# A change to a kernel

A Trainium2 kernel in raw Bass. Each change is traced through the code before it is run; then its result is given, and at the end why.

## The inputs

From the reference program:

~~~python
kernel_name = 'mk_cond_seq_d4_seqx_r8_60dc20'
~~~

The reference program's inputs, by name, type and shape:

~~~text
x: float32 [32, 32, 128]
cond_1024: float32 [32, 128]
L0_cond_ln_g: float32 [128]
L0_cond_ln_b: float32 [128]
L0_cond_Wg: float32 [128, 128]
L0_cond_bg: float32 [128]
L0_cond_Wb: float32 [128, 128]
L0_cond_bb: float32 [128]
L0_cond_Wqkv: float32 [384, 128]
L0_cond_bqkv: float32 [384]
L0_cond_Wp: float32 [128, 128]
L0_cond_bp: float32 [128]
L0_cond_W1: float32 [512, 128]
L0_cond_b1: float32 [512]
L0_cond_W2: float32 [128, 512]
L0_cond_b2: float32 [128]
L1_cond_ln_g: float32 [128]
L1_cond_ln_b: float32 [128]
L1_cond_W1: float32 [128, 128]
L1_cond_b1: float32 [128]
L1_cond_W2: float32 [128, 4096]
L1_cond_b2: float32 [4096]
L2_cond_g1: float32 [1]
L2_cond_g2: float32 [1]
L2_cond_gq: float32 [1]
L2_cond_gk: float32 [1]
L2_cond_Wqkv: float32 [384, 128]
L2_cond_bqkv: float32 [384]
L2_cond_Wproj: float32 [128, 128]
L2_cond_bproj: float32 [128]
L2_cond_Wfc1: float32 [512, 128]
L2_cond_bfc1: float32 [512]
L2_cond_Wfc2: float32 [128, 512]
L2_cond_bfc2: float32 [128]
L2_cond_Wada: float32 [768, 128]
L2_cond_bada: float32 [768]
L3_cond_W_ada: float32 [128, 128]
L3_cond_b_ada: float32 [128]
L3_cond_ln1_g: float32 [128]
L3_cond_ln1_b: float32 [128]
L3_cond_Wqkv: float32 [3072, 128]
L3_cond_qn_g: float32 [64]
L3_cond_qn_b: float32 [64]
L3_cond_kn_g: float32 [64]
L3_cond_kn_b: float32 [64]
L3_cond_Wout: float32 [128, 1024]
L3_cond_mlp_g: float32 [128]
L3_cond_mlp_b: float32 [128]
L3_cond_Wgate: float32 [8, 128]
L3_cond_fc1s: float32 [8, 512, 128]
L3_cond_b1s: float32 [8, 512]
L3_cond_fc2s: float32 [8, 128, 512]
L3_cond_b2s: float32 [8, 128]
~~~

## The kernel

This version passes the check below. Parts that the changes do not touch are left out, as marked.

~~~python
import math
from contextlib import ExitStack
import numpy as np
import concourse.bass as bass
from concourse import mybir
# ... lines 6 to 11 stand in the diff
P = 128
B, N, D = 32, 32, 128
TOK = B * N
HALF = TOK // 2
NT = TOK // P
TH = NT // 2
# ... lines 18 to 23 left out
FF = 512
NC = FF // P
# ... lines 26 to 33 left out
E = 8
CAP = TOK // E
TE = NT * E
EPS = 1e-5
EPS_N = 1e-12
# ... lines 39 to 45 stand in the diff
       "l2_bfc1_0", "l2_bfc1_1", "l2_bfc1_2", "l2_bfc1_3",
       "l2_bada_0", "l2_bada_1", "l2_bada_2", "l2_bada_3", "l2_bada_4", "l2_bada_5",
       "l3_bada", "l3_ln1g", "l3_ln1b", "l3_qg", "l3_qb", "l3_kg", "l3_kb", "l3_mg", "l3_mb"]
VCOL = {n: i for i, n in enumerate(VEC)}
NV = len(VEC)
def build(nc, xT, condT, vec, w0, consts, w1, w2, w3, wm1, wm2, b1s, b2s, l1b2, cands, tril, out):
    ctx = ExitStack()
    with ctx:
        def sb(name, cols, dt=F32, parts=P):
            return ctx.enter_context(nc.sbuf_tensor(name, [parts, cols], dt))
        sems = {}
        def sem(name):
            if name not in sems:
                sems[name] = ctx.enter_context(nc.semaphore(name))
            return sems[name]
        PS = ctx.enter_context(nc.psum_tensor("PS", [P, 8, 512], F32))
        XA = sb("XA", TOK)
        XB = sb("XB", TOK)
# ... lines 64 to 68 left out
        W1B = sb("W1B", 4 * RANK)
        W2 = sb("W2", 3 * P + P + FF + FF + 6 * P)
        W3S = sb("W3S", P + 3 * W3 + W3 + E)
        FC1 = W1[:, P:P + E * FF]
        FC2 = sb("FC2", E * FF)
# ... lines 74 to 80 stand in the diff
        mean8 = CO[:, 3 * P:4 * P]
        iota1 = CO[:, 4 * P:5 * P]
        bmask = CO[:, 5 * P:5 * P + BH]
        hmask = CO[:, 5 * P + BH:5 * P + BH + NH]
        def vcol(name, a=0, b=P):
            return V[a:b, VCOL[name]:VCOL[name] + 1]
        WK = sb("WK", 4 * TOK)
        T_, SQ, RS, HN = (WK[:, i * TOK:(i + 1) * TOK] for i in range(4))
        QT = sb("QT", TOK)
        AR1 = sb("AR1", 8 * TOK)
        AR2 = sb("AR2", 8 * TOK)
        KBD = AR1[:, 0:2 * NH * P].rearrange("p (b h n) -> p b h n", b=2, h=NH)
        HID = AR1[:, 4 * TOK:8 * TOK].rearrange("p (c n) -> p c n", c=NC)
        QK3 = AR1[:, 4 * TOK:8 * TOK].rearrange("p (b s c n) -> p b s c n", b=2, s=2, c=C3)
        VBD = AR2[:, 0:NT * NH * BT * VW].rearrange("p (t h b d) -> p t h b d", t=NT, h=NH, b=BT)
        V3 = AR2[:, 5 * TOK:5 * TOK + 3 * W3].rearrange("p (b n) -> p b n", b=3)
# ... lines 97 to 105 left out
        OA = sb("OA", TOK)
# ... lines 107 to 120 left out
        SH3 = sb("SH3", B)
        BP = sb("BP", 4)
        WPC = sb("WPC", P)
        KM = sb("KM", 1)
        SQ3 = AR1[:, 0:TOK], AR1[:, TOK:2 * TOK]
# ... lines 126 to 132 stand in the diff
        G16 = PTB[:, 0:TOK]
        JK = PTB[:, TOK:TOK + TOK // 2].bitcast(BF16)
        GE = QT[0:TE, 0:6 * P]
        ONE = QT[0:TE, 6 * P:7 * P]
        SM = sb("SM", TE)
        CT = sb("CT", 8)
        CI = sb("CI", 4, I32)
        MS = sb("MS", 80)
        PRED = sb("PRED", 2, BF16)
# ... lines 142 to 149 stand in the diff
        XG = OA[:, :]
        def gates(hf):
            return GT[:, hf * TH * E:(hf + 1) * TH * E].rearrange("p (t e) -> p t e", e=E).unsqueeze(2).broadcast_to([P, TH, NCAND, E])
        def gx(hf):
            return RS[:, hf * HALF:(hf + 1) * HALF].rearrange("p (t c e) -> p t c e", c=NCAND, e=E)
        OUT = XB[:, :]
        def half(ap, hf):
            return ap[:, hf * HALF:(hf + 1) * HALF]
        def bview(ap):
            return ap.rearrange("p (b n) -> p b n", b=BH)
        def bb(ap, hf):
            return ap[:, hf * BH:(hf + 1) * BH].unsqueeze(2).broadcast_to([P, BH, N])
# ... lines 162 to 190 left out
        def _(sp):
            sp.dma_start(CD[:, :], condT).then_inc(sem("ld_first"), 16)
            sp.dma_start(V[:, :], vec).then_inc(sem("ld_first"), 16)
            sp.dma_start(CO[:, :], consts).then_inc(sem("ld_first"), 16)
            sp.dma_start(XA[:, :], xT).then_inc(sem("ld_x"), 16)
            sp.dma_start(W0[:, :], w0).then_inc(sem("ld_w0"), 16)
            sp.dma_start(W2[:, :], w2).then_inc(sem("ld_w2"), 16)
            sp.dma_start(W1[:, :], w1).then_inc(sem("ld_w1"), 16)
            sp.dma_start(W1B[:, :], l1b2).then_inc(sem("ld_w1"), 16)
            sp.dma_start(W3S[:, :], w3).then_inc(sem("ld_w3"), 16)
            sp.dma_start(FC2[:, :], wm2).then_inc(sem("ld_m"), 16)
            sp.dma_start(B1[:, :], b1s).then_inc(sem("ld_m"), 16)
            sp.dma_start(B2[:, :], b2s.partition_broadcast(P)).then_inc(sem("ld_m"), 16)
            sp.dma_start(CU[:, :], cands).then_inc(sem("ld_m"), 16)
# ... lines 205 to 210 stand in the diff
            sp.wait_ge(sem("stored"), 16 * NT)
        @block.gpsimd
        def _(pool):
            nc.gpsimd.memset(EPSC[:, 0:1], EPS).then_inc(sem("eps_set"), 1)
            nc.gpsimd.memset(EPSC[:, 1:2], 0.5 * math.log(LN_SCALE)).then_inc(sem("eps_set"), 1)
# ... lines 216 to 222 left out
            for n in range(2 * NT):
                for hf in range(2):
                    if n == NT:
                        pool.wait_ge(sem("h1"), hf + 1)
                        nc.gpsimd.tensor_tensor(bview(half(HN, hf)), bview(half(XB, hf)), bb(GB, hf), ALU.add).then_inc(sem("h1_shift"), 1)
                hf = n % NT // TH
                pool.wait_ge(sem("k_sb"), 2 * (n // NT) + hf + 1)
                if n >= 2:
                    pool.wait_ge(sem("scores"), n - 1)
                c = n % NT * P
                nc.gpsimd.tensor_tensor(KBD[:, n % 2, HA:NH, :], SQ[:, c:c + P].unsqueeze(1).broadcast_to([P, NH - HA, P]),
# ... lines 234 to 261 stand in the diff
            def conditioning():
                pe.wait_ge(sem("ld_first"), 48)
                pe.wait_ge(sem("ld_w0"), 16)
                mm(PS[:, 4, 0:P], W0[:, 0:P], CD[:, :], start=True, stop=True)
                mm(PS[:, 4, P:2 * P], W0[:, P:2 * P], CD[:, :], start=True, stop=True).then_inc(sem("c_gb"), 1)
# ... lines 267 to 273 left out
            def later_conditioning(s):
                if s == 0:
# ... lines 276 to 286 left out
                    mm(PS[:, 1, 3 * P + 1:3 * P + 2], W2[:, 3 * P:4 * P], vcol("l2_bv"), start=True, stop=True).then_inc(sem("c_bv"), 1)
# ... lines 288 to 306 left out
            def scores(n):
                c = n % NT * P
                pe.wait_ge(sem("q_sb"), n // TH + 1)
# ... lines 310 to 317 left out
            def weighted_values(n):
                pe.wait_ge(sem("pt"), n + 1)
                pe.wait_ge(sem("vbd"), 4 * (n // TH + 1))
# ... lines 321 to 328 left out
            def tail0(hf, j):
                p, q = tail_banks(0, hf)
                if j == 0:
# ... lines 332 to 334 left out
                    pe.wait_ge(sem("oT"), TH * (hf + 1))
# ... lines 336 to 345 left out
                elif j == 3:
                    pe.wait_ge(sem("y1m"), hf + 1)
                    mm(q, BTT[:, hf * P:(hf + 1) * P], half(T_, hf), start=True, stop=True).then_inc(sem("y2"), 1)
# ... lines 349 to 353 left out
                elif j == 5:
                    pe.wait_ge(sem("y3m"), hf + 1)
                    mm(q, BTT[:, (2 + hf) * P:(3 + hf) * P], half(T_, hf), start=False, stop=True).then_inc(sem("y4"), 1)
# ... lines 357 to 378 left out
            def tail2(hf, j):
                p, q = tail_banks(1, hf)
                if j == 0:
                    pe.wait_ge(sem("oT"), NT + TH * (hf + 1))
# ... lines 383 to 386 left out
                elif j in (2, 3):
                    pe.wait_ge(sem("hn"), 4 + hf + 1)
                    for c in ((0, 1) if j == 2 else (2, 3)):
                        if c >= 2:
                            pe.wait_ge(sem("hid"), NC * hf + c - 1)
                        mm(p if c % 2 == 0 else q, W2[:, 4 * P + c * P:4 * P + (c + 1) * P], half(HN, hf),
                           start=True, stop=True).then_inc(sem("fc1_ps"), 1)
                elif j == 4:
                    pe.wait_ge(sem("hid"), NC * hf + NC - 1)
                    for c in range(NC):
                        if c == NC - 1:
                            pe.wait_ge(sem("hid"), NC * hf + NC)
# ... lines 399 to 437 left out
            def queries(t):
                pe.wait_ge(sem("hn"), 6 + (1 if t < TH else 2))
# ... lines 440 to 463 left out
            def scores3(t):
# ... lines 465 to 468 left out
                if t >= 3:
                    pe.wait_ge(sem("tail_read"), t - 2)
# ... lines 471 to 480 left out
            def av3(t, rnd):
                if rnd == 0:
# ... lines 483 to 485 left out
                    else:
                        pe.wait_ge(sem("x3"), t)
                        pe.wait_ge(sem("tail_read"), t - 1)
# ... lines 489 to 501 left out
            def tail(t):
                pe.wait_ge(sem("x3"), t + 1)
                mm(PS[:, 6, 256:256 + E], XA[:, t * P:(t + 1) * P], W3S[:, P + 4 * W3:P + 4 * W3 + E], start=True, stop=True)
                pe.transpose(PS[:, 6, 384:512], XA[:, t * P:(t + 1) * P], ident).then_inc(sem("tail"), 1)
# ... lines 506 to 537 left out
            pe.wait_ge(sem("tail_read"), NT - 1)
            tail(NT - 1)
            pe.wait_ge(sem("gate"), 1)
            for t in range(NT):
                if t % TH == 0:
                    pe.wait_ge(sem("gate_x"), t // TH + 1)
                m = pe.transpose(PS[:, t // 4, (t % 4) * P:(t % 4 + 1) * P], RS[:, t * P:(t + 1) * P], ident)
            m.then_inc(sem("gate_t"), 1)
            pe.transpose(PS[0:TE, 2, 0:P], GT[:, :], ident).then_inc(sem("gate_t"), 1)
            pe.wait_ge(sem("cb"), 3)
            for i in range(DIG):
                pe.wait_ge(sem("pred"), i + 1)
                mm(PS[:, 3, 0:1], CB[:, 2 * P:3 * P], PRED[:, 0:1], start=True, stop=True).then_inc(sem("digit"), 1)
            pe.wait_ge(sem("prefix"), 2)
            ends = GE[:, 3 * P - 1:4 * P:P]
            mm(PS[0:TE, 3, 0:2], TRI[0:TE, 0:TE], ends, start=True, stop=True)
# ... lines 554 to 621 stand in the diff
                A(half(SQ, hf), centred_bank(k, hf), ACT.Square).then_inc(sem("squared"), 1)
            def norm_sq_of(x, hf, w, n_w):
                act.wait_ge(sem(w), n_w)
                A(half(SQ, hf), half(x, hf), ACT.Square).then_inc(sem("squared"), 1)
            def norm_rs(k, hf):
# ... lines 627 to 631 left out
            def exp_rows(n):
                act.wait_ge(sem("shifted"), n + 1)
                A(EXB[:, n % 2, :], EXB[:, n % 2, :], ACT.Exp).then_inc(sem("exped"), 1)
            def masked_keys(n):
                act.wait_ge(sem("k_sb"), n // TH + 1)
# ... lines 637 to 642 left out
            def values_out(a, hf, b_):
                act.wait_ge(sem("v_ps"), 2 * a + hf + 1)
                for b in range(BT):
                    r = slice(32 * b, 32 * b + 32)
                    A(VBD[r, hf * TH:(hf + 1) * TH, :, b, 0:HD],
                      PS[r, b_, :].rearrange("p (t h d) -> p t h d", t=TH, h=NH), ACT.Identity).then_inc(sem("vbd"), 1)
            def tail0(hf, j):
                p, q = tail_banks(0, hf)
                if j == 0:
                    act.wait_ge(sem("bias_centred"), 1)
                    act.wait_ge(sem("centred"), 2 + hf + 1)
                    A(half(SQ, hf), q, ACT.Square, bias=BP[:, 2:3]).then_inc(sem("squared"), 1)
# ... lines 655 to 658 left out
                elif j == 3:
                    act.wait_ge(sem("y2"), hf + 1)
                    A(half(RS, hf), q, ACT.Gelu).then_inc(sem("y2g"), 1)
                    nc.scalar.preload_act_table_set("natural_log_exp_and_others")
                elif j == 5:
                    act.wait_ge(sem("y4"), hf + 1)
                    A(half(SQ, hf), q, ACT.Square).then_inc(sem("squared"), 1)
                elif j == 6:
                    norm_rs(2, hf)
                elif j == 7:
                    act.wait_ge(sem("q_ps"), 2 + hf + 1)
                    A(half(SQ, hf), p, ACT.Square, bias=vcol("l2_bq")).then_inc(sem("q_sq"), 1)
                    A(half(QT, hf), p, ACT.Identity, bias=vcol("l2_bq")).then_inc(sem("qb"), 1)
                    act.wait_ge(sem("k_ps"), 2 + hf + 1)
                    A(half(XB, hf), q, ACT.Square, bias=vcol("l2_bk")).then_inc(sem("k_sq"), 1)
                    A(half(T_, hf), q, ACT.Identity, bias=vcol("l2_bk")).then_inc(sem("kb"), 1)
# ... lines 675 to 679 left out
            def tail2(hf, j):
# ... lines 681 to 687 left out
                elif j in (2, 3):
                    for c in ((0, 1) if j == 2 else (2, 3)):
                        act.wait_ge(sem("fc1_ps"), NC * hf + c + 1)
                        A(half(HID[:, c, :], hf), p if c % 2 == 0 else q, ACT.Gelu_apprx_tanh,
                          bias=vcol(f"l2_bfc1_{c}")).then_inc(sem("hid"), 1)
# ... lines 693 to 702 left out
            A(CN[:, 0:P], PS[:, 5, 0:P], ACT.Square).then_inc(sem("c_sq"), 1)
            A(CN[:, 5 * P:6 * P], CD[:, :], ACT.Exp, scale=-1.0).then_inc(sem("c_exp"), 1)
# ... lines 705 to 710 left out
            A(HC[:, :], PS[:, 5, 2 * P:3 * P], ACT.Gelu, bias=vcol("l1_b1")).then_inc(sem("c_gelu"), 1)
            nc.scalar.preload_act_table_set("natural_log_exp_and_others")
            for hf in range(2):
                act.wait_ge(sem("k_ps"), hf + 1)
                A(half(SQ, hf), bank(6 + hf), ACT.Identity, bias=vcol("l0_bk")).then_inc(sem("k_sb"), 1)
                act.wait_ge(sem("q_ps"), hf + 1)
                A(half(QT, hf), bank(4 + hf), ACT.Identity, bias=vcol("l0_bq")).then_inc(sem("q_sb"), 1)
# ... lines 718 to 721 left out
            def early(step):
# ... lines 723 to 731 left out
                if step == 5:
                    act.wait_ge(sem("low_t"), 1)
                    for i in range(2):
                        A(BTT[:, i * 256:(i + 1) * 256], PS[:, 2, i * 256:(i + 1) * 256], ACT.Identity).then_inc(sem("low_tsb"), 1)
# ... lines 736 to 743 left out
            def square3(t, s, nm):
# ... lines 745 to 747 left out
                A(SQ3[s].rearrange("p (k n) -> p k n", k=2), PS[:, 2 * s:2 * s + 2, :], ACT.Square).then_inc(sem(nm + "sq"), 1)
            def turned3(t, s, g, b_, nm, ks=(0, 1)):
                for k in ks:
                    act.wait_ge(sem(nm + "p"), 2 * t + k + 1)
                    A(QK3[:, t % 2, s, 4 * k:4 * k + 4, :].rearrange("p c n -> p (c n)"), bank(4 + k),
                      ACT.Identity, bias=vcol(b_), scale=vcol(g)).then_inc(sem(nm), 1)
            def exp3(t):
                act.wait_ge(sem("shifted3"), t + 1)
                A(EXB[:, 0, :], EXB[:, 0, :], ACT.Exp, scale=1.0 / math.sqrt(HD3)).then_inc(sem("exped3"), 1)
            def out3(t, rnd):
# ... lines 758 to 760 left out
                A(O3[:, 4 * rnd:4 * rnd + 4, :].rearrange("p (k c) n -> p k (c n)", k=2), PS[:, 6:8, 256:512],
                  ACT.Identity).then_inc(sem("o3"), 1)
            def rs3(t, s, nm):
                rsqrt(st[2 + s], st[s], nm + "sum", t + 1, 1.0 / HD3, eps, zero, nm + "rs", t + 1)
            def values3(t):
# ... lines 766 to 768 left out
                A(V3[:, t % 3, :].rearrange("p (k n) -> p k n", k=2), PS[:, 4:6, :], ACT.Identity).then_inc(sem("v3s"), 1)
# ... lines 770 to 803 left out
            A(GT[:, :], GT[:, :], ACT.Exp).then_inc(sem("g_exp"), 1)
            rsqrt(MS[:, 40:48], MS[:, 8:24].rearrange("p (t s) -> p t s", s=2)[:, :, 1], "mv", NT, 1.0, eps, zero, "m_rs", 1)
            act.wait_ge(sem("gate"), 1)
            act.wait_ge(sem("gate_x"), 1)
            A(gx(1), gates(1), ACT.Identity).then_inc(sem("gate_x"), 1)
            act.wait_ge(sem("gate_t"), 1)
            A(G16.rearrange("p (k n) -> p k n", k=2), PS[:, 0:2, :], ACT.Identity).then_inc(sem("g16"), 1)
# ... lines 811 to 833 stand in the diff
            TT, TS, STT = v.tensor_tensor, v.tensor_scalar, v.scalar_tensor_tensor
            done = [0]
            def then(ins):
                done[0] += 1
                ins.then_inc(sem("dve_step"), 1)
                dve.wait_ge(sem("dve_step"), done[0])
            def centred_times(k, hf):
                dve.wait_ge(sem("rstd"), 2 * k + hf + 1)
                then(TT(half(T_, hf), centred_bank(k, hf), half(RS, hf), ALU.mult))
            dve.wait_ge(sem("ld_first"), 48)
            dve.wait_ge(sem("c_gb"), 1)
            then(TS(GM[:, :], PS[:, 4, 0:B], vcol("l0_bg"), None, ALU.add))
            then(TS(GB[:, :], PS[:, 4, P:P + B], vcol("l0_bb"), None, ALU.add))
            TS(GG[:, :], GM[:, :], vcol("l0_lng"), None, ALU.mult).then_inc(sem("c_gb_used"), 1)
            then(STT(GB[:, :], GM[:, :], vcol("l0_lnb"), GB[:, :], ALU.mult, ALU.add))
            then(TT(KM[:, :], vcol("l2_gq"), vcol("l2_gk"), ALU.mult))
            then(TS(KM[:, :], KM[:, :], 1.0 / math.sqrt(HD), None, ALU.mult))
            dve.wait_ge(sem("c_exp"), 1)
            then(TS(CN[:, 5 * P:6 * P], CN[:, 5 * P:6 * P], 1.0, None, ALU.add))
# ... lines 853 to 856 left out
            TS(CN[:, 4 * P:5 * P], CN[:, 4 * P:5 * P], vcol("l1_lng"), vcol("l1_lnb"), ALU.mult, ALU.add).then_inc(sem("c_ln"), 1)
            for hf in range(2):
                centred_times(0, hf)
                then(TT(bview(half(T_, hf)), bview(half(T_, hf)), bb(GG, hf), ALU.mult))
                TT(bview(half(HN, hf)), bview(half(T_, hf)), bb(GB, hf), ALU.add).then_inc(sem("hn"), 1)
            def later_conditioning(s):
# ... lines 863 to 876 left out
                elif s <= 4:
                    w = s - 1
                    dve.wait_ge(sem("w_low"), w + 1)
                    TT(AW4[:, w, :, :].rearrange("p b r -> p r b"),
                       PS[:, (2, 3, 0, 1)[w], 0:RANK * B].rearrange("p (r b) -> p r b", r=RANK),
                       W1B[:, w * RANK:(w + 1) * RANK].unsqueeze(2).broadcast_to([P, RANK, B]), ALU.add).then_inc(sem("low_sb"), 1)
# ... lines 883 to 886 left out
            def shift(n):
# ... lines 888 to 891 left out
                TT(EXB[:, n % 2, :].rearrange("p (h n) -> p h n", n=N), sc, mx.unsqueeze(2).broadcast_to([P, NH, N]),
                   ALU.subtract).then_inc(sem("shifted"), 1)
# ... lines 894 to 908 left out
            def floor_norm(k, hf):
                dve.wait_ge(sem("meansq"), 2 * k + hf + 1)
                TS(half(RS, hf), ms_bank(k, hf), FLOOR / D, None, ALU.max).then_inc(sem("floored"), 1)
            def scaled_by(hf, x, scale):
                then(TT(bview(half(HN, hf)), bview(half(x, hf)), bb(ADA6[:, scale, :], hf), ALU.mult))
            def modulate(k, hf, shift_):
                dve.wait_ge(sem("rstd"), 2 * k + hf + 1)
                then(TT(half(HN, hf), half(HN, hf), half(RS, hf), ALU.mult))
                TT(bview(half(HN, hf)), bview(half(HN, hf)), bb(ADA6[:, shift_, :], hf), ALU.add).then_inc(sem("hn"), 1)
# ... lines 918 to 927 left out
            def tail0(hf, j):
                p, q = tail_banks(0, hf)
                if j == 0:
                    dve.wait_ge(sem("proj"), hf + 1)
                    STT(half(XB, hf), p, BP[:, 0:1], half(XA, hf), ALU.add, ALU.add).then_inc(sem("h1"), 1)
                    dve.wait_ge(sem("squared"), 2 + hf + 1)
                    then(STT(bview(half(T_, hf)), bview(q), BP[:, 2:3], bb(GG, hf), ALU.add, ALU.mult))
                elif j == 1:
# ... lines 936 to 938 left out
                    TT(half(XB, hf), half(HN, hf), half(T_, hf), ALU.add).then_inc(sem("x_done"), 1)
                elif j == 2:
                    dve.wait_ge(sem("y1"), hf + 1)
                    TT(bview(half(T_, hf)), bview(p), mk, ALU.mult).then_inc(sem("y1m"), 1)
                elif j == 4:
                    dve.wait_ge(sem("y3"), hf + 1)
                    TT(bview(half(T_, hf)), bview(p), mk, ALU.mult).then_inc(sem("y3m"), 1)
# ... lines 946 to 951 left out
                elif j == 8:
# ... lines 953 to 955 left out
                    TT(half(SQ, hf), half(T_, hf), half(XB, hf), ALU.mult).then_inc(sem("k_sb"), 1)
# ... lines 957 to 959 left out
            def tail2(hf, j):
                p, q = tail_banks(1, hf)
                if j == 0:
                    dve.wait_ge(sem("proj"), 2 + hf + 1)
                    then(STT(bview(half(T_, hf)), bview(p), BP[:, 1:2], bb(ADA6[:, 2, :], hf), ALU.add, ALU.mult))
                    TT(half(XB, hf), half(XA, hf), half(T_, hf), ALU.add).then_inc(sem("h1"), 1)
# ... lines 966 to 969 left out
                elif j == 4:
                    dve.wait_ge(sem("fc2_ps"), hf + 1)
                    then(STT(bview(half(T_, hf)), bview(p), vcol("l2_bfc2"), bb(ADA6[:, 5, :], hf), ALU.add, ALU.mult))
                    TT(half(XB, hf), half(XB, hf), half(T_, hf), ALU.add).then_inc(sem("x_done"), 1)
                elif j == 6:
                    centred_times(4, hf)
                    STT(bview(half(HN, hf)), bview(half(T_, hf)), vcol("l3_ln1g"), bb(SH3, hf), ALU.mult, ALU.add).then_inc(sem("hn"), 1)
            def centre_weights3(s):
# ... lines 978 to 982 left out
                TT(w, w, mean.unsqueeze(2).broadcast_to([P, H3, HD3]), ALU.subtract).then_inc(sem("w3c"), 1)
# ... lines 984 to 986 left out
            TS(WPC[:, :], W0[:, 5 * P:6 * P], BP[:, 3:4], None, ALU.subtract).then_inc(sem("wpc"), 1)
# ... lines 988 to 1005 left out
            def summed(s, nm, t):
                dve.wait_ge(sem(nm + "sq"), t + 1)
                v.tensor_reduce(st[s], SQ3[s].rearrange("p (h d) -> p h d", h=H3), AX_X, ALU.add).then_inc(sem(nm + "sum"), 1)
            def scaled(s, nm, t):
# ... lines 1010 to 1012 left out
                TT(QK3N[s].rearrange("p (h d) -> p h d", h=H3),
                   PS[:, 2 * s:2 * s + 2, :].rearrange("p k (h d) -> p (k h) d", d=HD3),
                   st[2 + s].unsqueeze(2).broadcast_to([P, H3, HD3]), ALU.mult).then_inc(sem(nm + "n"), 1)
# ... lines 1016 to 1018 left out
            def shift3(t):
# ... lines 1020 to 1022 left out
                TT(ex4, sc, MX[:, 0:H3].rearrange("p (u c) -> p u c", u=2).unsqueeze(3).broadcast_to([P, 2, C3, N]),
                   ALU.subtract).then_inc(sem("shifted3"), 1)
# ... lines 1025 to 1041 left out
            def resid3(t):
                dve.wait_ge(sem("out3"), t + 1)
                TT(XA[:, t * P:(t + 1) * P], PS[:, 7, 256:256 + P], XB[:, t * P:(t + 1) * P], ALU.add).then_inc(sem("x3"), 1)
            def tail(t):
                dve.wait_ge(sem("tail"), t + 1)
                v.tensor_copy(LG[:, t * E:(t + 1) * E], PS[:, 6, 256:256 + E])
                v.tensor_copy(XT[:, t, :], PS[:, 6, 384:512]).then_inc(sem("tail_read"), 1)
                dve.wait_ge(sem("tail_read"), t + 1)
# ... lines 1050 to 1080 left out
            g3 = GT[:, :].rearrange("p (t e) -> p t e", e=E)
            dve.wait_ge(sem("mv"), NT)
            then(v.tensor_reduce(MS[:, 0:NT], lg, AX_X, ALU.max))
            TT(g3, lg, MS[:, 0:NT].unsqueeze(2).broadcast_to([P, NT, E]), ALU.subtract).then_inc(sem("g_shift"), 1)
            for i, src in enumerate((ident, iota1, TRI[:, 2 * TE:2 * TE + P])):
                if i == 2:
                    dve.wait_ge(sem("ld_m"), 96)
                v.tensor_copy(CB[:, i * P:(i + 1) * P], src).then_inc(sem("cb"), 1)
# ... lines 1089 to 1091 left out
            TT(g3, g3, MS[:, 32:40].unsqueeze(2).broadcast_to([P, NT, E]), ALU.mult).then_inc(sem("gate"), 1)
            dve.wait_ge(sem("gate"), 1)
# ... lines 1094 to 1105 left out
            for i in range(DIG):
                then(TS(JK, G16, cand.bitcast(F32), None, ALU.is_ge, ALU.add, accum_out=CT[:, 0:1]))
                TS(PRED[:, 0:1], CT[:, 0:1], float(CAP), None, ALU.is_ge).then_inc(sem("pred"), 1)
                dve.wait_ge(sem("digit"), i + 1)
                then(TS(dig, PS[:, 3, 0:1], float(1 << (28 - 4 * i)), None, ALU.mult))
# ... lines 1111 to 1114 left out
            thf = thr[0:TE, :].bitcast(F32)
            TS(eq, ge, thf, None, ALU.is_equal)
            then(TS(gt, ge, thf, None, ALU.is_gt))
            v.tensor_tensor_scan(pq, ONE, eq, 0.0, ALU.mult, ALU.add).then_inc(sem("prefix"), 1)
            v.tensor_tensor_scan(pg, ONE, gt, 0.0, ALU.mult, ALU.add).then_inc(sem("prefix"), 1)
            dve.wait_ge(sem("offsets"), 1)
            then(v.tensor_copy(CT[0:TE, 4:8], PS[0:TE, 3, 0:4]))
            then(TT(CT[0:TE, 5:6], CT[0:TE, 5:6], CT[0:TE, 6:7], ALU.add))
            STT(gt, pg, CT[0:TE, 4:5], gt, ALU.add, ALU.mult)
            then(STT(eq, pq, CT[0:TE, 5:6], eq, ALU.add, ALU.mult))
            TT(sl, gt, eq, ALU.add).then_inc(sem("slots"), 1)
            dve.wait_ge(sem("slots_t"), 1)
            then(v.tensor_copy(SM[:, :], PS[:, 3, 0:TE]))
            def onehot(e):
# ... lines 1129 to 1136 stand in the diff
                    dve.wait_ge(sem("e_fc1"), e + 1)
                    if e >= 2:
                        dve.wait_ge(sem("e_fc2"), e - 1)
# ... lines 1140 to 1153 stand in the diff
                dve.wait_ge(sem("scattered"), 2 * (E - 1) + 1 + t // 4)
                TT(OUT[:, t * P:(t + 1) * P], PS[:, 6 + t // 4, (t % 4) * P:(t % 4 + 1) * P], XT[:, t, :],
                   ALU.add).then_inc(sem("out_tile"), 1)
def _pack(inp):
    f = np.float32
    a = {k: np.asarray(v) for k, v in inp.items()}
# ... lines 1160 to 1163 left out
    ones = np.ones(P, f)
    def rows(w):
        return w.reshape(NG, NG, HD, -1).transpose(1, 0, 2, 3).reshape(w.shape)
    wqkv0 = L0["Wqkv"].reshape(NH * HD, 3, D)
    bqkv0 = L0["bqkv"].reshape(NH * HD, 3)
    feat = lambda b: rows(b.reshape(P, 1)).reshape(P)
    col = {
# ... lines 1171 to 1178 left out
        "l3_qg": np.tile(L3["qn_g"], 2), "l3_qb": np.tile(L3["qn_b"], 2),
        "l3_kg": np.tile(L3["kn_g"], 2), "l3_kb": np.tile(L3["kn_b"], 2),
# ... lines 1181 to 1186 left out
    part = np.arange(P)
# ... lines 1188 to 1195 left out
    w0 = np.concatenate([L0["Wg"].T, L0["Wb"].T, wqkv0[:, 0].T, wqkv0[:, 1].T, wqkv0[:, 2].T, rows(L0["Wp"].T)], axis=1)
    w1 = np.concatenate([L1["W1"], L1["W2"].reshape(P, 4, D, RANK).transpose(0, 1, 3, 2).reshape(P, -1)], axis=1)
    l1b2 = L1["b2"].reshape(4, D, RANK).transpose(1, 0, 2).reshape(P, -1)
    w2 = np.concatenate([L2["Wqkv"].T, rows(L2["Wproj"].T), L2["Wfc1"].T,
                         L2["Wfc2"].T.reshape(NC, P, P).transpose(1, 0, 2).reshape(P, -1), L2["Wada"].T], axis=1)
    w3 = np.concatenate([L3["W_ada"].T, L3["Wqkv"].T,
                         L3["Wout"].T.reshape(C3, P, P).transpose(1, 0, 2).reshape(P, -1), L3["Wgate"].T], axis=1)
    wm1 = L3["fc1s"].transpose(2, 0, 1).reshape(P, -1)
    wm2 = L3["fc2s"].transpose(2, 0, 1).reshape(NC, P, E, P).transpose(1, 2, 0, 3).reshape(P, -1)
    b1s = L3["b1s"].reshape(E, NC, P).transpose(2, 0, 1).reshape(P, -1)
    b2s = L3["b2s"].reshape(-1)
    shift = [28 - 4 * i for i in range(DIG)]
    cands = np.array([[c << shift[i] if i or c < 4 else 7 << 28 for i in range(DIG)] for c in range(NCAND)], np.int32)
    cands = np.repeat(cands, E, axis=0)
    te = np.arange(TE)
    same = te[:, None] % E == te[None, :] % E
    before = same & (te[:, None] // E < te[None, :] // E)
    ce = np.arange(P)
# ... lines 1214 to 1219 stand in the diff
def kernel(**inputs):
    import concourse.bacc as _bacc
    from concourse.bass_utils import run_bass_kernel_spmd as _run
    nc = _bacc.Bacc("TRN2", target_bir_lowering=False, num_devices=1)
    arrays, args = {}, []
    for name, a in _pack(inputs).items():
        a = np.ascontiguousarray(a)
        arrays[f"in_{name}"] = a
        args.append(nc.dram_tensor(f"in_{name}", a.shape, mybir.dt.from_np(a.dtype), kind="ExternalInput").ap())
    args.append(nc.dram_tensor("out_0", (TOK, D), F32, kind="ExternalOutput").ap())
    build(nc, *args)
    r = _run(nc, [arrays], core_ids=[0])
    return r.results[0]["out_0"].reshape(B, N, D)
~~~

## The check

Each version is built for the chip and then run in the instruction-level simulator with its race detector on. The run must end, and the outputs must be finite and agree with the reference within bounds. A version can fail by a data race, a semaphore race, a deadlock, NaN or inf, wrong values, a read of memory that it has not written, or a refusal by the build. The simulator fills memory that was never written with NaN and refuses most reads of bytes that still belong to an earlier tile.

## Change 1, to the kernel above

~~~diff
--- before.py
+++ after.py
@@ -6,6 +6,7 @@
 F32 = mybir.dt.float32
 BF16 = mybir.dt.bfloat16
 I32 = mybir.dt.int32
+U32 = mybir.dt.uint32
 ALU = mybir.AluOpType
 ACT = mybir.ActivationFunctionType
 AX_X = mybir.AxisListType.X
@@ -39,7 +40,8 @@
 LN_SCALE = 2.0 ** 24
 DIG = 8
 NCAND = P // E
-XW = D + E
+RW = 5
+AHEAD = 4
 VEC = ["l0_bg", "l0_bb", "l0_lng", "l0_lnb", "l0_bq", "l0_bk", "l0_bv", "l0_bp",
        "l1_lng", "l1_lnb", "l1_b1",
        "l2_g1", "l2_g2", "l2_gq", "l2_gk", "l2_bq", "l2_bk", "l2_bv", "l2_bproj", "l2_bfc2",
@@ -74,7 +76,7 @@
         B1 = sb("B1", E * NC)
         B2 = sb("B2", E * P)
         CU = sb("CU", DIG, I32)
-        TRI = sb("TRI", 2 * TE + P)
+        TRI = sb("TRI", 2 * TE + P + 1)
         ident = CO[:, 0:P]
         centre = CO[:, P:2 * P]
         mean_m = CO[:, 2 * P:3 * P]
@@ -126,7 +128,6 @@
         QK3N = AR1[:, 2 * TOK:3 * TOK], AR1[:, 3 * TOK:4 * TOK]
         XT = PT[:, :].rearrange("p (t d) -> p t d", t=NT)
         XN = HN.rearrange("p (t d) -> p t d", t=NT)
-        RX = T_.rearrange("p (t d) -> p t d", t=NT)
         HS = EX[:, :]
         GT = sb("GT", TE)
         LG = sb("LG", TE)
@@ -142,8 +143,11 @@
         CB = sb("CB", 3 * P, BF16)
         OHB = AR1[:, 0:4 * TOK].bitcast(BF16).rearrange("p (t e n) -> p t e n", t=NT, e=E)
         OTB = AR2[:, 0:4 * TOK].bitcast(BF16).rearrange("p (e t n) -> p e t n", e=E, t=NT)
-        XS = AR1[:, 4 * TOK:4 * TOK + 3 * NT * XW // 2].bitcast(BF16).rearrange("p (w t n) -> p w t n", w=3, t=NT)
-        GR = AR1[:, 6 * TOK:6 * TOK + E * XW].rearrange("p (e n) -> p e n", e=E)
+        ROW = sb("ROW", NT * E * RW, BF16)[:, :].rearrange("p (t e w) -> p t e w", t=NT, e=E)
+        IDX = sb("IDX", E, U32)
+        GV = sb("GV", E)
+        XR = AR1[:, 6 * TOK:6 * TOK + E * D].rearrange("p (e n) -> p e n", e=E)
+        xnd = nc.dram_tensor("xn_rows", (TOK, D), F32, kind="Internal").ap()
         YS = AR2[:, 4 * TOK:4 * TOK + 3 * TOK // 2].bitcast(BF16).rearrange("p (w e n) -> p w e n", w=3, e=E)
         YF = RS.rearrange("p (e n) -> p e n", e=E)
         YR = SQ.rearrange("p (e n) -> p e n", e=E)
@@ -205,6 +209,10 @@
             sp.dma_start(TRI[:, :], tril).then_inc(sem("ld_m"), 16)
             sp.wait_ge(sem("w_low"), 4)
             sp.dma_start(FC1, wm1).then_inc(sem("ld_m"), 16)
+            for k in range(2):
+                sp.wait_ge(sem("xn"), TH * (k + 1))
+                sp.dma_start(xnd[k * HALF:(k + 1) * HALF, :].rearrange("(t p) d -> p t d", p=P),
+                             XN[:, k * TH:(k + 1) * TH, :]).then_inc(sem("xn_stored"), 16)
             for t in range(NT):
                 sp.wait_ge(sem("out_tile"), t + 1)
                 sp.dma_start(out[t * P:(t + 1) * P, :], OUT[:, t * P:(t + 1) * P]).then_inc(sem("stored"), 16)
@@ -234,28 +242,34 @@
                                         hmask[:, HA:NH].unsqueeze(2).broadcast_to([P, NH - HA, P]), ALU.mult).then_inc(sem("kbd_p"), 1)
             nc.gpsimd.memset(PTB[:, :], 0.0).then_inc(sem("ptb_zero"), 1)
             g = nc.gpsimd
-            def split(src, rest, parts, tag, n):
-                if len(parts) == 3:
-                    g.tensor_copy(parts[0], src).then_inc(sem(tag + "_a"), 1)
-                    pool.wait_ge(sem(tag + "_a"), n)
-                g.tensor_tensor(rest, src, parts[0], ALU.subtract).then_inc(sem(tag + "_b"), 1)
-                pool.wait_ge(sem(tag + "_b"), n)
-                g.tensor_copy(parts[-2], rest).then_inc(sem(tag + "_c"), 1)
-                pool.wait_ge(sem(tag + "_c"), n)
-                return g.tensor_tensor(parts[-1], rest, parts[-2], ALU.subtract)
+            pool.wait_ge(sem("ld_m"), 96)
+            for t in range(NT):
+                g.memset(ROW[:, t, :, 0], float(t * P)).then_inc(sem("ids"), 1)
+                g.tensor_copy(ROW[:, t, :, 1], TRI[:, 2 * TE + P:2 * TE + P + 1].broadcast_to([P, E])).then_inc(sem("ids"), 1)
             pool.wait_ge(sem("gate"), 1)
             g3 = GT[:, :].rearrange("p (t e) -> p t e", e=E)
-            split(g3, LG[:, :].rearrange("p (t e) -> p t e", e=E), [XS[:, w, :, D:XW] for w in range(3)], "gs", 1).then_inc(sem("xs"), 2)
-            pool.wait_ge(sem("xs"), 2)
-            pool.wait_ge(sem("xn"), NT)
-            split(XN, RX, [XS[:, w, :, 0:D] for w in range(3)], "xsp", 1).then_inc(sem("xs"), 2)
-            for e in range(E):
-                pool.wait_ge(sem("yw"), 2 * e + 2)
-                g.tensor_tensor(YF[:, e, :], YR[:, e, :], YS[:, 0, e, :], ALU.subtract).then_inc(sem("yr"), 1)
-                pool.wait_ge(sem("yr"), e + 1)
-                g.tensor_copy(YS[:, 1, e, :], YF[:, e, :]).then_inc(sem("ym"), 1)
-                pool.wait_ge(sem("ym"), e + 1)
-                g.tensor_tensor(YS[:, 2, e, :], YF[:, e, :], YS[:, 1, e, :], ALU.subtract).then_inc(sem("ys"), 1)
+            l3 = LG[:, :].rearrange("p (t e) -> p t e", e=E)
+            g.tensor_copy(ROW[:, :, :, 2], g3).then_inc(sem("gate_hi"), 1)
+            pool.wait_ge(sem("gate_hi"), 1)
+            g.tensor_tensor(l3, g3, ROW[:, :, :, 2], ALU.subtract).then_inc(sem("gate_rest"), 1)
+            pool.wait_ge(sem("gate_rest"), 1)
+            g.tensor_copy(ROW[:, :, :, 3], l3).then_inc(sem("gate_mid"), 1)
+            pool.wait_ge(sem("gate_mid"), 1)
+            g.tensor_tensor(ROW[:, :, :, 4], l3, ROW[:, :, :, 3], ALU.subtract).then_inc(sem("gate_low"), 1)
+            pool.wait_ge(sem("xn_stored"), 32)
+            for s in range(E + AHEAD):
+                if s < E:
+                    pool.wait_ge(sem("idx"), s + 1)
+                    g.indirect_dma_start(XR[:, s, :], None, xnd,
+                                         bass.IndirectOffsetOnAxis(ap=IDX[:, s:s + 1], axis=0)).then_inc(sem(f"rows_{s % AHEAD}"), 16)
+                if s >= AHEAD:
+                    e = s - AHEAD
+                    pool.wait_ge(sem("yw"), 2 * e + 2)
+                    g.tensor_tensor(YF[:, e, :], YR[:, e, :], YS[:, 0, e, :], ALU.subtract).then_inc(sem("yr"), 1)
+                    pool.wait_ge(sem("yr"), e + 1)
+                    g.tensor_copy(YS[:, 1, e, :], YF[:, e, :]).then_inc(sem("ym"), 1)
+                    pool.wait_ge(sem("ym"), e + 1)
+                    g.tensor_tensor(YS[:, 2, e, :], YF[:, e, :], YS[:, 1, e, :], ALU.subtract).then_inc(sem("ys"), 1)
         @block.tensor
         def _(pe):
             mm = pe.matmul
@@ -554,68 +568,81 @@
             mm(PS[0:TE, 3, 2:4], TRI[0:TE, TE:2 * TE], ends, start=True, stop=True).then_inc(sem("offsets"), 1)
             pe.wait_ge(sem("slots"), 1)
             pe.transpose(PS[:, 3, 0:TE], GE[:, 4 * P:5 * P], ident[0:TE, 0:TE]).then_inc(sem("slots_t"), 1)
-            pe.wait_ge(sem("xs"), 4)
+            pe.wait_ge(sem("ids"), 2 * NT)
+            pe.wait_ge(sem("gate_low"), 1)
             otp = PS[:, 1, :].bitcast(BF16)
-            for s in range(E + 3):
+            def slot_rows(e):
+                pe.wait_ge(sem("onehot"), e + 1)
+                if e >= 1:
+                    pe.wait_ge(sem("gv"), e)
+                for t in range(NT):
+                    m = mm(PS[:, 0, 0:RW], OHB[:, t, e, :], ROW[:, t, e, :], start=(t == 0), stop=(t == NT - 1))
+                m.then_inc(sem("slot_rows"), 1)
+                if e >= 1:
+                    pe.wait_ge(sem("ot"), e)
+                for t in range(NT):
+                    m = pe.transpose(otp[:, t * P:(t + 1) * P], OHB[:, t, e, :], CB[:, 0:P])
+                m.then_inc(sem("ot_ps"), 1)
+            def turn_rows(e):
+                pe.wait_ge(sem(f"rows_{e % AHEAD}"), 16 * (e // AHEAD + 1))
+                if e >= 1:
+                    pe.wait_ge(sem("xg"), e)
+                pe.transpose(PS[:, 2, 0:P], XR[:, e, :], ident).then_inc(sem("xgt"), 1)
+            def expert1(e):
+                pe.wait_ge(sem("xg"), e + 1)
+                if e >= 2:
+                    pe.wait_ge(sem("e_b1"), e - 1)
+                if e == 0:
+                    pe.wait_ge(sem("ld_m"), 96)
+                for c in range(NC):
+                    m = mm(PS[:, 3 + e % 2, c * P:(c + 1) * P], FC1[:, e * FF + c * P:e * FF + (c + 1) * P],
+                           XG[:, e * P:(e + 1) * P], start=True, stop=True)
+                m.then_inc(sem("e_fc1"), 1)
+            def expert2(e):
+                pe.wait_ge(sem("e_h"), e + 1)
+                if e >= 1:
+                    pe.wait_ge(sem("e_y"), e)
+                for c in range(NC):
+                    m = mm(PS[:, 5, 0:P], HS[:, (e % 2) * FF + c * P:(e % 2) * FF + (c + 1) * P],
+                           FC2[:, e * FF + c * P:e * FF + (c + 1) * P], start=(c == 0), stop=(c == NC - 1))
+                m.then_inc(sem("e_fc2"), 1)
+            def scatter(e):
+                pe.wait_ge(sem("ys"), e + 1)
+                pe.wait_ge(sem("ot"), e + 1)
+                if e == 0:
+                    pe.wait_ge(sem("tail_read"), NT)
+                for t in range(NT):
+                    for w in range(3):
+                        m = mm(PS[:, 6 + t // 4, (t % 4) * P:(t % 4 + 1) * P], OTB[:, e, t, :], YS[:, w, e, :],
+                               start=(e == 0 and w == 0 and t % 4 == 0), stop=(e == E - 1 and w == 2),
+                               skip_group_check=True)
+                    if t % 4 == 3:
+                        m.then_inc(sem("scattered"), 1)
+            for e in range(AHEAD - 1):
+                slot_rows(e)
+            turn_rows(0)
+            slot_rows(AHEAD - 1)
+            for s in range(E + 2):
                 if s < E:
-                    e = s
-                    pe.wait_ge(sem("onehot"), e + 1)
-                    if e >= 1:
-                        pe.wait_ge(sem("gr"), e)
-                    for t in range(NT):
-                        for w in range(3):
-                            m = mm(PS[:, 0, 0:XW], OHB[:, t, e, :], XS[:, w, t, :], start=(t == 0 and w == 0),
-                                   stop=(t == NT - 1 and w == 2))
-                    m.then_inc(sem("gathered"), 1)
-                    if e >= 1:
-                        pe.wait_ge(sem("ot"), e)
-                    for t in range(NT):
-                        m = pe.transpose(otp[:, t * P:(t + 1) * P], OHB[:, t, e, :], CB[:, 0:P])
-                    m.then_inc(sem("ot_ps"), 1)
-                    pe.wait_ge(sem("gr"), e + 1)
-                    if e >= 1:
-                        pe.wait_ge(sem("xg"), e)
-                    pe.transpose(PS[:, 2, 0:P], GR[:, e, 0:P], ident).then_inc(sem("xgt"), 1)
+                    expert1(s)
+                if s + AHEAD < E:
+                    slot_rows(s + AHEAD)
+                if s + 1 < E:
+                    turn_rows(s + 1)
                 if 1 <= s <= E:
-                    e = s - 1
-                    pe.wait_ge(sem("xg"), e + 1)
-                    if e >= 2:
-                        pe.wait_ge(sem("e_b1"), e - 1)
-                    if e == 0:
-                        pe.wait_ge(sem("ld_m"), 96)
-                    for c in range(NC):
-                        m = mm(PS[:, 3 + e % 2, c * P:(c + 1) * P], FC1[:, e * FF + c * P:e * FF + (c + 1) * P],
-                               XG[:, e * P:(e + 1) * P], start=True, stop=True)
-                    m.then_inc(sem("e_fc1"), 1)
-                if 2 <= s <= E + 1:
-                    e = s - 2
-                    pe.wait_ge(sem("e_h"), e + 1)
-                    if e >= 1:
-                        pe.wait_ge(sem("e_y"), e)
-                    for c in range(NC):
-                        m = mm(PS[:, 5, 0:P], HS[:, (e % 2) * FF + c * P:(e % 2) * FF + (c + 1) * P],
-                               FC2[:, e * FF + c * P:e * FF + (c + 1) * P], start=(c == 0), stop=(c == NC - 1))
-                    m.then_inc(sem("e_fc2"), 1)
-                if s >= 3:
-                    e = s - 3
-                    pe.wait_ge(sem("ys"), e + 1)
-                    if e == 0:
-                        pe.wait_ge(sem("tail_read"), NT)
-                    for t in range(NT):
-                        for w in range(3):
-                            m = mm(PS[:, 6 + t // 4, (t % 4) * P:(t % 4 + 1) * P], OTB[:, e, t, :], YS[:, w, e, :],
-                                   start=(e == 0 and w == 0 and t % 4 == 0), stop=(e == E - 1 and w == 2),
-                                   skip_group_check=True)
-                        if t % 4 == 3:
-                            m.then_inc(sem("scattered"), 1)
+                    expert2(s - 1)
+                if s >= 2:
+                    scatter(s - 2)
         @block.scalar
         def _(act):
             A = nc.scalar.activation
             eps, half_ln, zero = (EPSC[:, i:i + 1] for i in range(3))
+            ln_done = [0]
             def rsqrt(out_, in_, w_in, n_in, scale, bias, out_bias, tag, n):
                 act.wait_ge(sem(w_in), n_in)
-                A(out_, in_, ACT.Ln, bias=bias, scale=scale).then_inc(sem(tag + "_ln"), 1)
-                act.wait_ge(sem(tag + "_ln"), n)
+                ln_done[0] += 1
+                A(out_, in_, ACT.Ln, bias=bias, scale=scale).then_inc(sem("ln_done"), 1)
+                act.wait_ge(sem("ln_done"), ln_done[0])
                 A(out_, out_, ACT.Exp, bias=out_bias, scale=-0.5).then_inc(sem(tag), 1)
             def norm_sq(k, hf):
                 act.wait_ge(sem("centred"), {0: 0, 1: 2, 4: 4}[k] + hf + 1)
@@ -811,23 +838,25 @@
             act.wait_ge(sem("m_nb"), 1)
             for t in range(NT):
                 A(XN[:, t, :], XT[:, t, :], ACT.Identity, bias=MS[:, 48 + t:49 + t], scale=MS[:, 40 + t:41 + t]).then_inc(sem("xn"), 1)
-            for s in range(E + 1):
-                if s < E:
-                    e = s
-                    act.wait_ge(sem("gathered"), e + 1)
-                    A(GR[:, e, :], PS[:, 0, 0:XW], ACT.Identity).then_inc(sem("gr"), 1)
-                if s >= 1:
-                    e = s - 1
-                    act.wait_ge(sem("e_b1"), e + 1)
-                    h = HS[:, (e % 2) * FF:(e % 2 + 1) * FF]
-                    A(h, h, ACT.Gelu_apprx_tanh).then_inc(sem("e_h"), 1)
-                if s < E:
-                    e = s
-                    act.wait_ge(sem("xgt"), e + 1)
-                    A(XG[:, e * P:(e + 1) * P], PS[:, 2, 0:P], ACT.Identity, bias=vcol("l3_mb"),
-                      scale=vcol("l3_mg")).then_inc(sem("xg"), 1)
-                    act.wait_ge(sem("ot_ps"), e + 1)
-                    A(OTB[:, e, :, :].rearrange("p t n -> p (t n)"), PS[:, 1, :].bitcast(BF16), ACT.Identity).then_inc(sem("ot"), 1)
+            def turned_onehot(e):
+                act.wait_ge(sem("ot_ps"), e + 1)
+                A(OTB[:, e, :, :].rearrange("p t n -> p (t n)"), PS[:, 1, :].bitcast(BF16), ACT.Identity).then_inc(sem("ot"), 1)
+            def expert_in(e):
+                act.wait_ge(sem("xgt"), e + 1)
+                A(XG[:, e * P:(e + 1) * P], PS[:, 2, 0:P], ACT.Identity, bias=vcol("l3_mb"),
+                  scale=vcol("l3_mg")).then_inc(sem("xg"), 1)
+            for e in range(AHEAD - 1):
+                turned_onehot(e)
+            expert_in(0)
+            turned_onehot(AHEAD - 1)
+            for e in range(E):
+                act.wait_ge(sem("e_b1"), e + 1)
+                h = HS[:, (e % 2) * FF:(e % 2 + 1) * FF]
+                A(h, h, ACT.Gelu_apprx_tanh).then_inc(sem("e_h"), 1)
+                if e + 1 < E:
+                    expert_in(e + 1)
+                if e + AHEAD < E:
+                    turned_onehot(e + AHEAD)
         @block.vector
         def _(dve):
             v = nc.vector
@@ -1129,8 +1158,15 @@
                 for t in range(NT):
                     m = TS(OHB[:, t, e, :], CB[:, P:2 * P], SM[:, t * E + e:t * E + e + 1], None, ALU.is_equal)
                 m.then_inc(sem("onehot"), 1)
-            onehot(0)
-            onehot(1)
+            def rows_read(e):
+                dve.wait_ge(sem("slot_rows"), e + 1)
+                with nc.allow_low_precision(reason="a row number is an integer below 1024"):
+                    v.tensor_reduce(IDX[:, e:e + 1], PS[:, 0, 0:2], AX_X, ALU.add).then_inc(sem("idx"), 1)
+                v.tensor_reduce(GV[:, e:e + 1], PS[:, 0, 2:RW], AX_X, ALU.add).then_inc(sem("gv"), 1)
+            for e in range(AHEAD):
+                onehot(e)
+                if e >= 1:
+                    rows_read(e - 1)
             for s in range(E + 1):
                 if s < E:
                     e = s
@@ -1140,14 +1176,16 @@
                     TT(HS[:, (e % 2) * FF:(e % 2 + 1) * FF].rearrange("p (c n) -> p c n", c=NC),
                        bank(3 + e % 2).rearrange("p (c n) -> p c n", c=NC),
                        B1[:, e * NC:(e + 1) * NC].unsqueeze(2).broadcast_to([P, NC, P]), ALU.add).then_inc(sem("e_b1"), 1)
-                    if e + 2 < E:
-                        onehot(e + 2)
+                    if AHEAD - 1 + e < E:
+                        rows_read(AHEAD - 1 + e)
+                    if e + AHEAD < E:
+                        onehot(e + AHEAD)
                 if s >= 1:
                     e = s - 1
                     dve.wait_ge(sem("e_fc2"), e + 1)
                     TT(YF[:, e, :], PS[:, 5, 0:P], B2[:, e * P:(e + 1) * P], ALU.add).then_inc(sem("e_y"), 1)
                     dve.wait_ge(sem("e_y"), e + 1)
-                    gate = GR[:, e, P + e:P + e + 1]
+                    gate = GV[:, e:e + 1]
                     TS(YS[:, 0, e, :], YF[:, e, :], gate, None, ALU.mult).then_inc(sem("yw"), 1)
                     TS(YR[:, e, :], YF[:, e, :], gate, None, ALU.mult).then_inc(sem("yw"), 1)
             for t in range(NT):
@@ -1214,6 +1252,7 @@
     digit = (ce[:, None] % E == ce[None, :] % E) & (ce[:, None] // E >= 1)
     pad = np.zeros((P - TE, 2 * TE), bool)
     tril = np.concatenate([np.concatenate([np.concatenate([before, same], axis=1), pad]), digit], axis=1).astype(f)
+    tril = np.concatenate([tril, part[:, None].astype(f)], axis=1)
     return {"xT": a["x"].reshape(TOK, D).T, "condT": cond, "vec": vec, "w0": w0, "consts": consts, "w1": w1,
             "w2": w2, "w3": w3, "wm1": wm1, "wm2": wm2, "b1s": b1s, "b2s": b2s, "l1b2": l1b2,
             "cands": cands, "tril": tril}
~~~

### Trace

1. The hunks, in order.
- Constants: `U32`, `RW = 5`, `AHEAD = 4`; `XW` is dropped. `TRI` gains one column.
- Buffers: `RX`, `XS`, `GR` go. `ROW` (320 bf16), `IDX` (8 uint32), `GV` (8 fp32), `XR` on `AR1[:, 6*TOK:7*TOK]` and DRAM `xn_rows` come.
- Sync: two stores of `XN`, waits on `xn`, semaphore `xn_stored`.
- Pool: fills `ROW` (`ids`, `gate_hi`, `gate_rest`, `gate_mid`, `gate_low`), eight indirect gathers (`idx`, `rows_0..3`), and the residual split delayed by four trips.
- PE: `slot_rows`, `turn_rows`, `expert1`, `expert2`, `scatter` in banks 0 to 7.
- ACT: one `ln_done` for every `rsqrt`; the expert loop is reordered.
- DVE: `rows_read`, onehots four ahead, gate taken from `GV`.
- Pack: `tril` gets a partition number column.

2. Shapes. `TRI` has 64*2 + 128 + 1 = 257 columns; `tril` was 128 + 128 wide and becomes 257. The new column is `part`, `np.arange(P)`. `ROW` has 8*8*5 = 320 elements, matching the rearrange. `XR` is 8*128 = 1024 columns, ending at 7*TOK in an `AR1` of 8*TOK. Growth is 640 + 32 + 32 + 4 bytes per partition, too small to total.

3. Row numbers. `ROW[:, t, :, 0]` is t*128, at most 896, which is 7*128 and exact in bf16; column 1 is 0..127, exact too. `OHB[:, t, e, :]` as stationary selects one token per slot, so `PS[slot, 0, 0:2]` holds t*128 and p. Their sum is token t*128+p. The store uses `"(t p) d -> p t d"`, so DRAM row t*128+p is `XN[p, t, :]`; half k covers t = 4k..4k+3. The mapping agrees. CAP is 1024/8 = 128 = P, so every slot has a token and no index leaves 0..1023.

4. Who fills `ROW` before PE reads it? Pool waits `ld_m` 96, which is all six loads (FC2, B1, B2, CU, TRI, FC1), then writes columns 0 and 1 with 16 `ids` increments. Column 2 is followed by a wait on `gate_hi`, the rest by `gate_rest`, column 3 by `gate_mid`; column 4 increments `gate_low`. PE waits `ids` 16 and `gate_low` 1, so all five are covered. Can the `ld_m` wait block? FC1 waits for `w_low` 4, which comes from early PE work, while Pool is already past its `kbd` work. No cycle shows. Pool operands are all SBUF, legal for it.

5. Gate split: `gate_rest` overwrites `LG` in place of logits. The old split also wrote its rest into `LG`, after the same `gate` wait, and `g3` is only read. The three bf16 parts summed by `tensor_reduce` over columns 2:5 rebuild the gate.

6. DRAM ordering. SP waits `xn` 4 then 8, stores, and adds 16 twice. Pool waits `xn_stored` 32, the full total of both, before any gather. The Trainium skill's page on DMA says that only the complete count means all data has landed; 32 of 32 meets it.

7. Gather semaphores: can `rows_0` >= 16 be met by the increments of gather 4? Pool issues gather 4 after `idx` 5. That is `rows_read(4)`, run in DVE trip 1 after `e_fc1` 2. `expert1(1)` follows `turn_rows(1)`, itself after `turn_rows(0)` with its wait on `rows_0` 16. So gather 4 starts only after that wait was met. The last one, gather 7 on `rows_3`, needs `idx` 8, from DVE trip 4 after `e_fc1` 5; `turn_rows(3)` precedes `expert1(4)`. Shared names never have two gathers in flight.

8. Bank 0. `slot_rows(e)` waits `gv` >= e. `rows_read(e-1)` reads columns 0:2 and then 2:5; the second read increments `gv`. The Trainium skill's PSUM page describes the Vector queue as strict FIFO, so the first read is finished too. Transposes go to bank 1 behind `ot` >= e. Bank 2 is behind `xg` >= e, bank 5 behind `e_y`, banks 3 and 4 behind `e_b1` >= e-1. Earlier users of banks 0, 1 and 3 end before `onehot`, since DVE copies `SM` from bank 3 first.

9. Deadlock, prologue. DVE: onehot 0, onehot 1, read 0, onehot 2, read 1, onehot 3, read 2. PE: rows 0, 1, 2, turn 0, rows 3. `slot_rows(3)` needs `gv` 3 and `ot` 3; ACT does turned 0, 1, 2 before `expert_in(0)`. Turn 0 needs gather 0, needing only `idx` 1. `expert1(0)` needs `xg` 1. All can run.

10. Main trips. s=0: `e_fc1` 1 lets DVE do `e_b1` 1, read 3, onehot 4; `slot_rows(4)` needs `onehot` 5, `gv` 4, `ot` 4, all available. s=1: `expert1(1)` needs `xg` 2, given after gelu 0; DVE then does read 4 and onehot 5; `slot_rows(5)` passes; `expert2(0)` uses `e_h` 1. s=2: `slot_rows(6)` needs `onehot` 7, from DVE trip 2 after `e_fc1` 3 and `e_fc2` 1, both issued. `scatter(0)` needs `ys` 1: Pool trip 4 needs `idx` 5 and `yw` 2, both from DVE trip 1. s=3: `turn_rows(4)` needs gather 4, issued at Pool trip 4. Last: s=9 runs `scatter(7)`, fed by Pool trip 11 with `yw` 16. Counts: 4+4 slot rows, 3+5 reads, 4+4 onehots, 1+7 turns, each eight.

11. `GV` as a pointer scalar on the engine that wrote it. The Trainium skill's VectorE page says a statistic used by the following instruction with no semaphore is stale. For e=7, `gv` 8 is awaited by nobody, since there is no `slot_rows(8)`. But read 7 is in DVE trip 4, and that trip then adds `e_y` and waits `e_y` 5; being later in the same FIFO, its completion covers the `GV` write. Use comes at s=8. For e=0 PE waits `gv` 1 and DVE waits `slot_rows` 2 afterwards. Closed.

12. `IDX` and `idx`. The reduce reads fp32 PSUM and writes uint32 SBUF, inside `allow_low_precision`; values below 1024 are exact in fp32. Pool waits `idx` s+1 before gather s. Each column is written once. GpSimd is the proper issuer of an indirect DMA.

13. `ln_done`. Every `rsqrt` adds one and waits for the running count, all on ACT in program order, so the k-th wait needs k increments. Unprinted lines might name an old `_ln` semaphore; nothing printed does.

14. Removed waits. Pool's `xn` wait is replaced by `xn_stored` 32. `XR` overlays the former `QK3` and `HID` space, used by layers long finished before `idx` 1, which follows `tail`, the gate and `onehot`. `XS` no longer occupies it. `YF` and `YR` for expert e start at `e_fc2` e+1, later than the `RS` transposes.

15. Weighing: the riskiest new access is the gather through reused `rows_{s % AHEAD}`, closed by `pool.wait_ge(sem("idx"), s + 1)` with DVE's `e_fc1` wait. The `GV` read is next, closed by the `e_y` wait. Nothing printed is left open, so a pass is expected, with some doubt over unprinted lines.

Verdict before the run: it passes the check (chance of passing: 86 in 100).

### Result

The version passed the check. It also gave the right result on a Trainium2 chip.

## Why change 1 passed

A near version failed with a semaphore race:

~~~text
SemaphoreRace: PE (I-2031) waits for semaphore $128 rows >= 16, which can be met by Pool (I-185) (incremented it to 16) and also by Pool (I-193) (incremented it to 48): on hardware the wait may pass after either.
~~~

From that version to this one:

~~~diff
--- before.py
+++ after.py
@@ -262,5 +262,5 @@
                     pool.wait_ge(sem("idx"), s + 1)
                     g.indirect_dma_start(XR[:, s, :], None, xnd,
-                                         bass.IndirectOffsetOnAxis(ap=IDX[:, s:s + 1], axis=0)).then_inc(sem("rows"), 16)
+                                         bass.IndirectOffsetOnAxis(ap=IDX[:, s:s + 1], axis=0)).then_inc(sem(f"rows_{s % AHEAD}"), 16)
                 if s >= AHEAD:
                     e = s - AHEAD
@@ -585,5 +585,5 @@
                 m.then_inc(sem("ot_ps"), 1)
             def turn_rows(e):
-                pe.wait_ge(sem("rows"), 16 * (e + 1))
+                pe.wait_ge(sem(f"rows_{e % AHEAD}"), 16 * (e // AHEAD + 1))
                 if e >= 1:
                     pe.wait_ge(sem("xg"), e)
@@ -638,8 +638,10 @@
             A = nc.scalar.activation
             eps, half_ln, zero = (EPSC[:, i:i + 1] for i in range(3))
+            ln_done = [0]
             def rsqrt(out_, in_, w_in, n_in, scale, bias, out_bias, tag, n):
                 act.wait_ge(sem(w_in), n_in)
-                A(out_, in_, ACT.Ln, bias=bias, scale=scale).then_inc(sem(tag + "_ln"), 1)
-                act.wait_ge(sem(tag + "_ln"), n)
+                ln_done[0] += 1
+                A(out_, in_, ACT.Ln, bias=bias, scale=scale).then_inc(sem("ln_done"), 1)
+                act.wait_ge(sem("ln_done"), ln_done[0])
                 A(out_, out_, ACT.Exp, bias=out_bias, scale=-0.5).then_inc(sem(tag), 1)
             def norm_sq(k, hf):
~~~

The gathers were the easiest place to break. Pool can issue up to three before PE has taken the first one's rows (the fourth needs `idx` 4, which follows `e_fc1` 1), and PE waits for each one's data. The near version gave all eight gathers one semaphore: `then_inc(sem("rows"), 16)`, with `pe.wait_ge(sem("rows"), 16 * (e + 1))`. Its message says the wait for `rows >= 16` can be met by Pool I-185 (to 16) and by I-193 (to 48). Those are likely the first and third gathers, as each adds 16.

The deciding rule is in the Trainium skill's DMA page: a DMA's 16 engines finish independently, so increments of a later DMA in flight can fill an earlier one's count. PE could then transpose an `XR` row block not fully landed.

The passing version uses `sem(f"rows_{s % AHEAD}")` and waits `16 * (e // AHEAD + 1)`. Gathers 0 to 3 have separate names. Gather 4 reuses `rows_0` only after `pool.wait_ge(sem("idx"), s + 1)` reaches 5. That increment comes from `rows_read(4)`, after `dve.wait_ge(sem("e_fc1"), e + 1)` reaches 2. PE issues `expert1(1)` after `turn_rows(0)`, whose wait on `rows_0` has then passed. Gathers 5 to 7 follow the same chain.

The trace in hindsight. Step 7 decided it, and step 15 rightly ranked the reused `rows_` semaphores as the main risk.
Step 11 is false in "waits `e_y` 5": DVE trip 4 handles e = 3, so it waits `e_y` 4. The conclusion stands, because that increment still follows read 7 on the same queue.
Step 9 is false in "needing only `idx` 1": Pool also waits `pool.wait_ge(sem("xn_stored"), 32)` and the gate waits before gather 0. No cycle follows.
Step 8 (earlier users of the banks), step 13 (other `_ln` names) and step 14 (earlier users of `AR1`) rested partly on left-out lines. The pass settles these doubts for the checker, and the chip gave the right result.

To carry over. When indirect gathers are issued several ahead, check that no two in flight share a completion semaphore unless each wait on it counts both, and that each reuse of a name that a wait does not count is issued only after that wait has passed or after the increments that it counts have all arrived.
